# Expert phase: one more stage in the index pipeline, residual gather and output scatter reordered, start-up work redistributed between GpSimd and VectorE

A Trainium2 kernel in raw Bass, reviewed for correctness before it was run.

## The reference

~~~python
import numpy as np
import jax
import jax.numpy as jnp
def _softmax(x, axis=-1):
    return jax.nn.softmax(x, axis=axis)
def _gelu(x):
    return jax.nn.gelu(x, approximate=True)
def _silu(x):
    return jax.nn.silu(x)
def _sigmoid(x):
    return jax.nn.sigmoid(x)
def _layernorm(x, axis=-1, eps=1e-05):
    m = jnp.mean(x, axis=axis, keepdims=True)
    v = jnp.var(x, axis=axis, keepdims=True)
    return (x - m) / jnp.sqrt(v + eps)
def _scatter_add(tgt, idx, src, axis=0):
    return tgt.at[idx].add(src)
def _segment_sum(src, seg, n):
    return jax.ops.segment_sum(src, seg, n)
kernel_name = 'mk_gps_d1_gnn_r8_a27c6f'
def setup_inputs(seed: int=0):
    np.random.seed(seed)
    _w = jnp.asarray
    def _rec_inputs():
        import jax
        import jax.numpy as jnp
        _gk = jax.random.key(seed)
        x = -0.0002117 + 1 * jax.random.normal(jax.random.fold_in(_gk, 1), (12500, 256), jnp.float32)
        _s = jax.random.randint(jax.random.fold_in(_gk, 2), (100000,), 0, 12500, jnp.int32)
        _d = jax.random.randint(jax.random.fold_in(_gk, 3), (100000,), 0, 12500, jnp.int32)
        _loop = jnp.arange(12500, dtype=jnp.int32)
        src = jnp.concatenate([_s, _d, _loop])
        dst = jnp.concatenate([_d, _s, _loop])
        _o = jnp.argsort(dst, stable=True)
        src = src[_o]
        dst = dst[_o]
        edge_weight = jax.random.uniform(jax.random.fold_in(_gk, 12), (212500,), jnp.float32, 0.0, 1)
        return (x, src, dst, edge_weight)
    x, src, dst, edge_weight = _rec_inputs()
    def _L0_gnn_setup():
        import jax, jax.numpy as jnp
        import numpy as np
        N_NODES = 12500
        N_EDGES = 400000
        NFEAT = 256
        NHID = 256
        def _gcn_layer(x, W, b, edge_weight, edge_src, edge_dst):
            support = x @ W
            msgs = support[edge_src] * edge_weight[:, None]
            agg = jax.ops.segment_sum(msgs, edge_dst, num_segments=N_NODES)
            return agg + b
        key = jax.random.key(seed)
        ks = jax.random.split(key, 8)
        x = jax.random.normal(ks[0], (N_NODES, NFEAT), dtype=jnp.float32)
        W1 = jax.random.normal(ks[1], (NFEAT, NHID), dtype=jnp.float32) / np.sqrt(NFEAT)
        b1 = jax.random.normal(ks[2], (NHID,), dtype=jnp.float32) * 0.01
        W2 = jax.random.normal(ks[3], (NHID, NHID), dtype=jnp.float32) / np.sqrt(NHID)
        b2 = jax.random.normal(ks[4], (NHID,), dtype=jnp.float32) * 0.01
        edge_weight = jax.random.uniform(ks[5], (N_EDGES,), dtype=jnp.float32)
        edge_src = jax.random.randint(ks[6], (N_EDGES,), 0, N_NODES, dtype=jnp.int32)
        edge_dst = jax.random.randint(ks[7], (N_EDGES,), 0, N_NODES, dtype=jnp.int32)
        return {'x': x, 'W1': W1, 'b1': b1, 'W2': W2, 'b2': b2, 'edge_weight': edge_weight, 'edge_src': edge_src, 'edge_dst': edge_dst}
    _L0_gnn_all = _L0_gnn_setup()
    _L0_gnn_in = {k: v for k, v in _L0_gnn_all.items() if k in ('W1', 'b1', 'W2', 'b2')}
    del _L0_gnn_all
    def _L0_mix_setup():
        import jax, jax.numpy as jnp
        import numpy as np
        NHEAD = 8
        ATT_EPS = 1e-06
        LN_EPS = 1e-05
        def _layernorm(x, g, b):
            mu = jnp.mean(x, axis=-1, keepdims=True)
            var = jnp.mean(jnp.square(x - mu), axis=-1, keepdims=True)
            return (x - mu) * jax.lax.rsqrt(var + LN_EPS) * g + b
        key = jax.random.key(seed)
        ks = jax.random.split(key, 7)
        N, L, C = (4, 2048, 256)
        s = 1.0 / np.sqrt(C)
        return {'x': jax.random.normal(ks[0], (N, L, C), jnp.float32), 'Wq': jax.random.normal(ks[1], (C, C), jnp.float32) * s, 'Wk': jax.random.normal(ks[2], (C, C), jnp.float32) * s, 'Wv': jax.random.normal(ks[3], (C, C), jnp.float32) * s, 'Wm': jax.random.normal(ks[4], (C, C), jnp.float32) * s, 'W1': jax.random.normal(ks[5], (2 * C, 2 * C), jnp.float32) * (1.0 / np.sqrt(2 * C)), 'W2': jax.random.normal(ks[6], (2 * C, C), jnp.float32) * (1.0 / np.sqrt(2 * C)), 'g1': jnp.ones((C,), jnp.float32), 'b1': jnp.zeros((C,), jnp.float32), 'g2': jnp.ones((C,), jnp.float32), 'b2': jnp.zeros((C,), jnp.float32)}
    _L0_mix_all = _L0_mix_setup()
    _L0_mix_in = {k: v for k, v in _L0_mix_all.items() if k in ('Wq', 'Wk', 'Wv', 'Wm', 'W1', 'W2', 'g1', 'b1', 'g2', 'b2')}
    del _L0_mix_all
    def _L0_ffn_setup():
        import math
        import jax, jax.numpy as jnp
        import numpy as np
        CAPACITY_FACTOR = 1.25
        key = jax.random.key(seed)
        ks = jax.random.split(key, 5)
        B, L, D, F, E = (8, 1024, 256, 1024, 8)
        h = jax.random.normal(ks[0], (B, L, D), dtype=jnp.float32)
        gate_w = jax.random.normal(ks[1], (D, E), dtype=jnp.float32) * 0.02
        gate_b = jnp.zeros((E,), dtype=jnp.float32)
        w1 = jax.random.normal(ks[2], (E, D, F), dtype=jnp.float32) * (1.0 / math.sqrt(D))
        b1 = jnp.zeros((E, F), dtype=jnp.float32)
        w2 = jax.random.normal(ks[3], (E, F, D), dtype=jnp.float32) * (1.0 / math.sqrt(F))
        b2 = jnp.zeros((E, D), dtype=jnp.float32)
        return {'h': h, 'gate_w': gate_w, 'gate_b': gate_b, 'w1': w1, 'b1': b1, 'w2': w2, 'b2': b2}
    _L0_ffn_all = _L0_ffn_setup()
    _L0_ffn_in = {k: v for k, v in _L0_ffn_all.items() if k in ('gate_w', 'gate_b', 'w1', 'b1', 'w2', 'b2')}
    del _L0_ffn_all
    return {'x': x, 'src': src, 'dst': dst, 'edge_weight': edge_weight, 'L0_gnn_W1': _L0_gnn_in['W1'], 'L0_gnn_b1': _L0_gnn_in['b1'], 'L0_gnn_W2': _L0_gnn_in['W2'], 'L0_gnn_b2': _L0_gnn_in['b2'], 'L0_mix_Wq': _L0_mix_in['Wq'], 'L0_mix_Wk': _L0_mix_in['Wk'], 'L0_mix_Wv': _L0_mix_in['Wv'], 'L0_mix_Wm': _L0_mix_in['Wm'], 'L0_mix_W1': _L0_mix_in['W1'], 'L0_mix_W2': _L0_mix_in['W2'], 'L0_mix_g1': _L0_mix_in['g1'], 'L0_mix_b1': _L0_mix_in['b1'], 'L0_mix_g2': _L0_mix_in['g2'], 'L0_mix_b2': _L0_mix_in['b2'], 'L0_ffn_gate_w': _L0_ffn_in['gate_w'], 'L0_ffn_gate_b': _L0_ffn_in['gate_b'], 'L0_ffn_w1': _L0_ffn_in['w1'], 'L0_ffn_b1': _L0_ffn_in['b1'], 'L0_ffn_w2': _L0_ffn_in['w2'], 'L0_ffn_b2': _L0_ffn_in['b2']}
def reference(x, src, dst, edge_weight, L0_gnn_W1, L0_gnn_b1, L0_gnn_W2, L0_gnn_b2, L0_mix_Wq, L0_mix_Wk, L0_mix_Wv, L0_mix_Wm, L0_mix_W1, L0_mix_W2, L0_mix_g1, L0_mix_b1, L0_mix_g2, L0_mix_b2, L0_ffn_gate_w, L0_ffn_gate_b, L0_ffn_w1, L0_ffn_b1, L0_ffn_w2, L0_ffn_b2):
    import jax
    import jax.numpy as jnp
    def _L0_gnn_ref(x, W1, b1, W2, b2, edge_weight, edge_src, edge_dst):
        import jax, jax.numpy as jnp
        import numpy as np
        N_NODES = 12500
        N_EDGES = 400000
        NFEAT = 256
        NHID = 256
        def _gcn_layer(x, W, b, edge_weight, edge_src, edge_dst):
            support = x @ W
            msgs = support[edge_src] * edge_weight[:, None]
            agg = jax.ops.segment_sum(msgs, edge_dst, num_segments=N_NODES)
            return agg + b
        h = jax.nn.elu(_gcn_layer(x, W1, b1, edge_weight, edge_src, edge_dst))
        h = jax.nn.elu(_gcn_layer(h, W2, b2, edge_weight, edge_src, edge_dst))
        return h
    def _L0_mix_ref(x, Wq, Wk, Wv, Wm, W1, W2, g1, b1, g2, b2):
        import jax, jax.numpy as jnp
        import numpy as np
        NHEAD = 8
        ATT_EPS = 1e-06
        LN_EPS = 1e-05
        def _layernorm(x, g, b):
            mu = jnp.mean(x, axis=-1, keepdims=True)
            var = jnp.mean(jnp.square(x - mu), axis=-1, keepdims=True)
            return (x - mu) * jax.lax.rsqrt(var + LN_EPS) * g + b
        N, L, C = x.shape
        H = NHEAD
        D = C // H
        q = (x @ Wq).reshape(N, L, H, D)
        k = (x @ Wk).reshape(N, L, H, D)
        v = (x @ Wv).reshape(N, L, H, D)
        Q = jax.nn.elu(q) + 1.0
        K = jax.nn.elu(k) + 1.0
        v = v / L
        KV = jnp.einsum('nshd,nshv->nhdv', K, v)
        Z = 1.0 / (jnp.einsum('nlhd,nhd->nlh', Q, K.sum(axis=1)) + ATT_EPS)
        msg = jnp.einsum('nlhd,nhdv,nlh->nlhv', Q, KV, Z) * L
        msg = msg.reshape(N, L, C) @ Wm
        msg = _layernorm(msg, g1, b1)
        h = jnp.concatenate([x, msg], axis=-1) @ W1
        h = jax.nn.relu(h) @ W2
        msg = _layernorm(h, g2, b2)
        return x + msg
    def _L0_ffn_ref(h, gate_w, gate_b, w1, b1, w2, b2):
        import math
        import jax, jax.numpy as jnp
        import numpy as np
        CAPACITY_FACTOR = 1.25
        B, L, D = h.shape
        E = gate_w.shape[1]
        T = B * L
        C = max(1, math.ceil(CAPACITY_FACTOR * T / E))
        x = h.reshape(T, D)
        logits = x @ gate_w + gate_b
        probs = jax.nn.softmax(logits, axis=-1)
        idx = jnp.argmax(probs, axis=-1)
        prb = jnp.take_along_axis(probs, idx[:, None], axis=1)[:, 0]
        one_hot = jax.nn.one_hot(idx, E, dtype=jnp.float32)
        pos = (jnp.cumsum(one_hot, axis=0) * one_hot).sum(-1).astype(jnp.int32) - 1
        kept = pos < C
        pos_safe = jnp.where(kept, pos, C)
        buf = jnp.zeros((E, C, D), dtype=h.dtype).at[idx, pos_safe].set(x, mode='drop')
        hmid = jax.nn.relu(jnp.einsum('ecd,edf->ecf', buf, w1) + b1[:, None, :])
        ybuf = jnp.einsum('ecf,efd->ecd', hmid, w2) + b2[:, None, :]
        pos_g = jnp.minimum(pos, C - 1)
        y_tok = ybuf[idx, pos_g] * (prb * kept)[:, None]
        y = y_tok.reshape(B, L, D)
        y = jnp.nan_to_num(y, nan=0.0, posinf=10000.0, neginf=-10000.0)
        return y
    xn = _layernorm(x, axis=-1)
    x = x + _L0_gnn_ref(xn, L0_gnn_W1, L0_gnn_b1, L0_gnn_W2, L0_gnn_b2, edge_weight, src, dst) + _L0_mix_ref(xn[None], L0_mix_Wq, L0_mix_Wk, L0_mix_Wv, L0_mix_Wm, L0_mix_W1, L0_mix_W2, L0_mix_g1, L0_mix_b1, L0_mix_g2, L0_mix_b2)[0]
    x = x + _L0_ffn_ref(_layernorm(x, axis=-1)[None], L0_ffn_gate_w, L0_ffn_gate_b, L0_ffn_w1, L0_ffn_b1, L0_ffn_w2, L0_ffn_b2)[0]
    return x
_drawn_inputs = setup_inputs
def setup_inputs(seed=0):
    import zlib
    import numpy as np
    out = dict(_drawn_inputs(seed))
    spreads = {'L0_mix_g1': (1.0, 0.596),
     'L0_mix_b1': (0.0, 0.616),
     'L0_mix_g2': (1.0, 0.2),
     'L0_mix_b2': (0.0, 0.449),
     'L0_ffn_gate_b': (0.0, 0.491),
     'L0_ffn_b1': (0.0, 0.8),
     'L0_ffn_b2': (0.0, 0.8)}
    factors = {'L0_gnn_b1': 7.97,
     'L0_gnn_b2': 8.0,
     'L0_ffn_gate_w': 2.994,
     'L0_ffn_w1': 3.305,
     'L0_ffn_w2': 2.732}
    for name, (base, spread) in spreads.items():
        noise = np.random.default_rng([zlib.crc32(name.encode()), seed]).standard_normal(out[name].shape)
        drawn = base * np.exp(spread * noise) if base else spread * noise
        out[name] = jnp.asarray(drawn.astype(out[name].dtype))
    for name, factor in factors.items():
        out[name] = (out[name] * factor).astype(out[name].dtype)
    return out
~~~

## The kernel before

This version passed the check below.

Parts that the change does not touch are left out, as marked.

~~~python
import concourse.bass as bass
from concourse import mybir
from contextlib import ExitStack
import numpy as np
F32 = mybir.dt.float32
I32 = mybir.dt.int32
U8 = mybir.dt.uint8
ALU = mybir.AluOpType
ACT = mybir.ActivationFunctionType
AX = mybir.AxisListType
P = 128
N = 12500
D = 256
KD = D // P
E = 212500
GROUP = 4
TURN = 4
SUB = 2
BANKS = TURN // SUB
SLOTS = GROUP * TURN
TURNS = -(-E // (P * SLOTS))
NCH = TURNS * SLOTS
NT = TURNS
NP = NT * P
WIN = 64
LN_EPS = 1e-5
ATT_EPS = 1e-6
H = 8
HC = P // (D // H)
HD = D // H
KVW = P + HC
BANK = 512
KVS = P + 1
F1 = 512
NE = 8
F = 1024
FC = F // P
CAP = -(-5 * N // (4 * NE))
ROWS = -(-CAP // P) * P
TB = 256
TRASH = NE * ROWS
GROUPS = TRASH // P
HOT = 4
PB = 2
PSLOTS = 4
PAIR = 2
LAG = 8
UNITS = 2 * -(-N // (2 * P))
SPARE = UNITS * P
AGG = SPARE + WIN
TABLES = "natural_log_exp_and_others"
LOG_WIN = 6
LOG_TB = 8
LOG_SPARE = 3
LOG_P = 7
# ... lines 56 to 60 left out
def semaphores(nc, ctx, suffix=""):
    taken = []
    def sem(name):
        taken.append(nc.alloc_semaphore(name=f"{name}{suffix}"))
# ... lines 65 to 70 left out
class Memory:
    pass
def load_values(nc, engine, of, most):
    return nc.values_load_multi_w_load_instructions(of, engines=(engine,), min_val=0, max_val=most)[1]
def two_by_two(engine, loops, body, peeled=1):
# ... lines 76 to 83 left out
def prepare(nc, m):
    with ExitStack() as ctx:
        def sb(name, shape, dt):
            return ctx.enter_context(nc.sbuf_tensor(name, shape, dt))
# ... lines 88 to 148 left out
        with nc.Block("prepare") as block:
            @block.sync
            def _(sp):
# ... lines 152 to 162 left out
                for to, of in consts:
                    sp.dma_start(to, of).then_inc(consts_loaded, 16)
                sp.wait_ge(consts_loaded, 16 * len(consts))
            @block.scalar
            def _(act):
# ... lines 168 to 180 left out
                act.wait_ge(zero_set, 1)
                act.dma_start(m.xn[NP:NP + P, :], m.zeros[:, 0:D]).then_inc(pad_stored, 16)
                act.wait_ge(pad_stored, 16)
                for s in range(PSLOTS):
                    act.wait_ge(xn_stored[s], 16 * loops)
            @block.gpsimd
            def _(pool):
                nc.gpsimd.memset(m.zeros[:, :], 0.0).then_inc(zero_set, 1)
                nc.gpsimd.memset(m.ones[:, :], 1.0).then_inc(zero_set, 1)
                nc.gpsimd.iota(iota_i[:, :], [[1, WIN]], base=0, channel_multiplier=0).then_inc(iotas_done, 1)
                nc.gpsimd.iota(node_i[:, :], [[P, NT]], base=0, channel_multiplier=1).then_inc(iotas_done, 1)
                nc.gpsimd.iota(taken[:, :], [[0, 1]], base=(1 - LAG) * P, channel_multiplier=P).then_inc(taken_ready, 1)
                pool.wait_ge(zero_set, 2)
                nc.gpsimd.affine_select(out=m.ident[:, :], in_=m.zeros[:, 0:P], compare_op=ALU.not_equal, fill=1.0,
                                        base=0, pattern=[[-1, P]], channel_multiplier=1).then_inc(iotas_done, 1)
                nc.gpsimd.affine_select(out=m.upto[:, :], in_=m.ones[:, :], compare_op=ALU.is_ge, fill=0.0,
                                        base=0, pattern=[[1, P]], channel_multiplier=-1).then_inc(iotas_done, 1)
                pool.wait_ge(spans_done, 2)
                pool.dma_start(m.low_dram[:, :], low[:, :]).then_inc(spans_stored, 16)
                pool.dma_start(m.more_dram[:, :], more[:, :]).then_inc(spans_stored, 16)
                pool.wait_ge(spans_stored, 32)
                pool.dma_start(low_all[:, :],
                             m.low_dram.rearrange("(o t) g -> o (t g)", o=1).to_broadcast([P, TURNS * TURN])
# ... lines 204 to 289 left out
def gather(nc, m, layer, source, mixer, denser):
    with ExitStack() as ctx:
        def sb(name, shape, dt=F32):
            return ctx.enter_context(nc.sbuf_tensor(f"{name}{layer}", shape, dt))
        sem = semaphores(nc, ctx, layer)
        def ps(name, a, b):
            bank = ctx.enter_context(nc.psum_tensor(f"{name}{layer}", [P, BANK], F32))
            return bank[:, 0:a * b].rearrange("p (a b) -> p a b", a=a)
        def shared(name, one, two):
            bank = ctx.enter_context(nc.psum_tensor(f"{name}{layer}", [P, BANK], F32))
# ... lines 300 to 341 left out
        with nc.Block(f"gather{layer}") as block:
            @block.sync
            def _(sp):
# ... lines 345 to 349 left out
                def turn(i, u):
                    sp.wait_ge(rows_loaded[u][BANKS - 1], 16 * GROUP * SUB * i)
                    sp.dma_start(idx[:, u, :], m.in_src[bass.ds(2 * i + u, 1)].rearrange("o p c -> (o p) c")
                                 ).then_inc(idx_loaded[u], 16)
                    mix.free(sp, i - 1, u)
# ... lines 355 to 367 left out
                dense.sp_end(sp)
            @block.gpsimd
            def _(pool):
                with pool.Fori(0, loops) as i:
                    for u in range(2):
                        pool.wait_ge(idx_loaded[u], 16 * i + 16)
                        wait_apart(pool, rows_used[u], i + 1, m.pool_passed)
                        for k in range(SLOTS):
                            nc.gpsimd.indirect_dma_start(
                                out=rows[:, u, k, :], out_offset=None, in_=source,
                                in_offset=bass.IndirectOffsetOnAxis(ap=idx[:, u, k:k + 1], axis=0)
                            ).then_inc(rows_loaded[u][k // (GROUP * SUB)], 16)
            @block.vector
            def _(dve):
                def take(t, u):
                    nc.vector.tensor_copy(rel_now[:, u, :], m.dst_rel[:, bass.ds(t * SLOTS, SLOTS)]
                                          ).then_inc(rel_ready, 1)
                    nc.vector.tensor_copy(wgt_now[:, u, :], m.wgt[:, bass.ds(t * SLOTS, SLOTS)]
                                          ).then_inc(rel_ready, 1)
                    dve.wait_ge(rel_ready, 2 * t + 2)
# ... lines 388 to 393 left out
                def turn(i, u):
# ... lines 395 to 404 left out
                    dense.dve(dve, i, u, 2)
                    low = load_values(nc, mybir.EngineType.DVE, m.table[0:1, bass.ds(t, 1), 0:TURN], N - 1)
                    first, end = load_values(nc, mybir.EngineType.DVE, m.table[0:1, bass.ds(t, 1), TURN:TURN + 2], NP)
                    wait_apart(dve, summed, t + 1, m.passed)
                    for g in range(TURN):
# ... lines 410 to 445 left out
            def _(pe):
# ... lines 447 to 449 left out
                def turn(i, u):
                    t = 2 * i + u
                    first, end = load_values(nc, mybir.EngineType.PE, m.table[0:1, bass.ds(t, 1), TURN:TURN + 2], NP)
                    mix.pe(pe, i, u, 0)
                    if not before_first(i, u, 1):
# ... lines 455 to 476 left out
def dense_first(nc, m, sb, sem, ps, shared):
# ... lines 478 to 495 left out
    def copy_nodes(act, j, u, n):
        nc.scalar.copy(nodes[:, :, :], m.agg[:, :, bass.ds(n * P, P)]).then_inc(nodes_ready, 1)
    def product(pe, j, u):
        pe.wait_ge(nodes_ready, 2 * j + (u + 1))
# ... lines 500 to 518 left out
    def store(sp, j, u, n):
        sp.wait_ge(h_ready, 2 * j + (u + 1))
        sp.dma_start(m.h1[bass.ds(n * P, P), :], h[:, u, :]).then_inc(h_stored[u], 16)
    def due(i, u):
        return not before_first(i, u, LAG)
# ... lines 524 to 604 left out
def keys_values(nc, m, sb, sem, ps, shared):
# ... lines 606 to 613 left out
    values = sb("values", [P, KD, KVS])
    turned = ps("kv_turned", KD, P)
    proj = [ps(f"kv_proj{n}_", 1, D) for n in range(2)]
    total = ps("kv_total", KD, KVS)
# ... lines 618 to 630 left out
    def load(sp, t, u):
        sp.dma_start(tile[:, u, :], m.xn[bass.ds(t * P, P), :]).then_inc(tile_loaded[u], 16)
    def load_weights(sp):
        for to, of in ((w_k, m.in_w_k), (w_v, m.in_w_v)):
            sp.dma_start(to[:, :, :], of.rearrange("(k p) n -> p k n", p=P)).then_inc(weights_loaded, 16)
    def free(sp, i, u):
        sp.wait_ge(tile_turned, 2 * i + (u + 1))
    def pe_begin(pe):
        pe.wait_ge(weights_loaded, 32)
        nc.tensor.matmul(total[:, :, :], m.ident[:, :], m.zeros[:, :].rearrange("p (k n) -> p k n", k=KD),
                         start=True, stop=False)
    def pe(pe, i, u, place):
        t = 2 * i + u
        if place == 0:
            pe.wait_ge(tile_loaded[u], 16 * i + 16)
            for h in range(KD):
                last = nc.tensor.transpose(turned[:, h, :], tile[:, u, h * P:(h + 1) * P], m.ident[:, :])
            last.then_inc(tile_turned, 1)
        if place == 1:
# ... lines 650 to 659 left out
    def pe_end(pe):
        nc.tensor.matmul(total[:, :, :], m.ident[:, :], m.zeros[:, :].rearrange("p (k n) -> p k n", k=KD),
                         start=False, stop=True).then_inc(total_done, 1)
    def dve(dve, i, u, place):
# ... lines 664 to 671 left out
    def act(act, i, u, place):
# ... lines 673 to 675 left out
        act.wait_ge(tile_turned, t + 1)
        nc.scalar.copy(xt[:, :, :], turned[:, :, :]).then_inc(xt_ready, 1)
        act.wait_ge(projected, t + 1)
        nc.scalar.copy(values[:, :, 0:P], proj[1][:, 0, :].rearrange("p (k n) -> p k n", k=KD)).then_inc(values_ready, 1)
        nc.scalar.copy(values[:, :, P:KVS],
                       m.valid[:, bass.ds(t, 1)].rearrange("p (o n) -> p o n", o=1).to_broadcast([P, KD, 1])
                       ).then_inc(values_ready, 1)
        act.wait_ge(k_min_ready, t + 1)
# ... lines 684 to 702 left out
def attend(nc, m, sb, sem, ps, shared):
# ... lines 704 to 713 left out
    hidden = sb("hidden", [P, F1 // P, P])
    scaled = sb("scaled", [P, D])
    result = sb("result", [P, 2, D])
    stats = sb("stats", [P, 2, 6])
    mv = sb("mv", [P, 2, 2])
# ... lines 719 to 759 left out
    def load(sp, t, u):
        sp.dma_start(tile[:, u, :], m.xn[bass.ds(t * P, P), :]).then_inc(tile_loaded[u], 16)
    def free(sp, i, u):
        sp.wait_ge(base_ready, 2 * i + (u + 1))
    def store(sp, i, u):
        t = 2 * i + u
        sp.wait_ge(mixed, t + 1)
        sp.dma_start(m.mix[bass.ds(t * P, P), :], result[:, u, :]).then_inc(stored[u], 16)
        sp.wait_ge(stored[u], 16 * i + 16)
        sp.sem_inc(result_free[u], 1)
# ... lines 770 to 796 left out
    def pe(pe, i, u, place):
# ... lines 798 to 815 left out
        if place == 4:
# ... lines 817 to 822 left out
            for o in range(F1 // P):
                for k in range(2 * KD):
                    of = xt[:, u, k, :] if k < KD else norm_t[:, k - KD, :]
                    last = nc.tensor.matmul(hidden_ps[:, o, :], m.w_1[:, k, o * P:(o + 1) * P], of,
                                            start=(k == 0), stop=(k == 2 * KD - 1))
            last.then_inc(hidden_done, 1)
# ... lines 829 to 857 left out
    def output(dve, t, u):
        inverse_sd(dve, t, 1)
        normalise(dve, scaled[:, :], 1).then_inc(scaled_ready, 1)
        dve.wait_ge(scaled_ready, 2 * t + 1)
        nc.vector.tensor_tensor(scaled[:, :], scaled[:, :], m.ln2_gh[:, :], ALU.mult).then_inc(scaled_ready, 1)
        dve.wait_ge(scaled_ready, 2 * t + 2)
        nc.vector.tensor_tensor(result[:, u, :], result[:, u, :], scaled[:, :], ALU.add).then_inc(mixed, 1)
    def dve_begin(dve):
        min_query(dve, 0)
    def dve(dve, i, u, place):
# ... lines 868 to 885 left out
        if place == 2:
# ... lines 887 to 891 left out
            dve.sem_inc(m.passed, 1)
            nc.vector.tensor_tensor(result[:, u, :], tile[:, u, :], m.ln2_b[:, :], ALU.add).then_inc(base_ready, 1)
            inverse_sd(dve, t, 0)
            normalise(dve, msg[:, :], 0).then_inc(normed_ready, 1)
# ... lines 896 to 939 left out
def dense_second(nc, m, sb, sem, ps, shared):
# ... lines 941 to 947 left out
    exps = sb("exps", [P, D])
    x2 = sb("x2_now", [P, 2, D])
    xf = sb("xf_rows", [P, 2, D])
    xf_t = sb("xf_t", [P, KD, P])
# ... lines 952 to 981 left out
    LN_STEPS = 4
# ... lines 983 to 986 left out
    def copy_nodes(act, j, u, n):
        nc.scalar.copy(nodes[:, :, :], m.agg[:, :, bass.ds(n * P, P)]).then_inc(nodes_ready, 1)
    def exponential(act, j, u):
        act.wait_ge(pre_ready, count(j, u) + 1)
# ... lines 991 to 1024 left out
    def residual(dve, j, u, fresh):
# ... lines 1026 to 1036 left out
        dve.wait_ge(parts_ready, 2 * c + 2)
        nc.vector.tensor_tensor(x2[:, u, :], mix_in[:, u, :], exps[:, :], ALU.add).then_inc(x2_ready, 1)
        dve.wait_ge(x2_ready, c + 1)
        nc.vector.bn_stats(stats[:, :], x2[:, u, :]).then_inc(ln_step, 1)
        wait_apart(dve, ln_step, LN_STEPS * c + 1, m.passed)
        nc.vector.bn_aggr(mv[:, :], stats[:, :]).then_inc(ln_step, 1)
        dve.wait_ge(ln_step, LN_STEPS * c + 2)
        nc.vector.tensor_scalar(var[:, :], mv[:, 1:2], LN_EPS, None, ALU.add).then_inc(var_ready, 1)
    def normalise(dve, j, u, fresh):
# ... lines 1046 to 1055 left out
        dve.wait_ge(ln_step, LN_STEPS * c + 4)
        nc.vector.tensor_scalar(xf[:, u, :], x2[:, u, :], mv[:, 0:1], inv_sd[:, :], ALU.subtract, ALU.mult
                                ).then_inc(xf_ready, 1)
    def take_logits(dve, j, u, n):
        dve.wait_ge(logits_done, count(j, u) + 1)
        nc.vector.tensor_tensor(m.logits[:, bass.ds(n, 1), :], logit_ps[:, :, :],
                                m.gate_b[:, :].rearrange("p (o e) -> p o e", o=1), ALU.add).then_inc(logits_ready, 1)
    def load(sp, j, u, n, fresh):
        if not fresh:
            sp.wait_ge(x2_ready, count(j, u) - 1)
        sp.dma_start(x_in[:, u, :], m.x[bass.ds(n * P, P), :]).then_inc(x_loaded[u], 16)
        sp.dma_start(mix_in[:, u, :], m.mix[bass.ds(n * P, P), :]).then_inc(mix_loaded[u], 16)
    def store(sp, j, u, n):
        sp.wait_ge(x2_ready, count(j, u) + 1)
        sp.dma_start(m.x2[bass.ds(n * P, P), :], x2[:, u, :]).then_inc(x2_stored[u], 16)
        sp.dma_start(m.out[bass.ds(n * P, P), :], x2[:, u, :]).then_inc(x2_stored[u], 16)
        sp.wait_ge(xf_ready, count(j, u) + 1)
        sp.dma_start(m.xf[bass.ds(n * P, P), :], xf[:, u, :]).then_inc(xf_stored[u], 16)
    def since(i, u, turns):
        return not before_first(i, u, turns)
# ... lines 1076 to 1202 left out
def load_expert(sp, m, e, u):
    one = slice(e, e + 1) if isinstance(e, int) else bass.ds(e, 1)
    sp.dma_start(m.w1[u][:, :, :], m.w_e1[one].rearrange("o (k p) f -> p (o k) f", p=P)).then_inc(m.weights_loaded[u], 16)
    sp.dma_start(m.w2[u][:, :, :], m.w_e2[one].rearrange("o (k p) f -> p (o k) f", p=P)).then_inc(m.weights_loaded[u], 16)
    sp.dma_start(m.b1[u][:, :], m.in_b_e1[:, one, :].rearrange("p o f -> p (o f)")).then_inc(m.weights_loaded[u], 16)
    sp.dma_start(m.b2[u][:, :], m.in_b_e2[one, :].to_broadcast([P, D])).then_inc(m.weights_loaded[u], 16)
def route(nc, m):
    with ExitStack() as ctx:
        def sb(name, shape, dt=F32):
            return ctx.enter_context(nc.sbuf_tensor(name, shape, dt))
        sem = semaphores(nc, ctx)
        def ps(name):
            bank = ctx.enter_context(nc.psum_tensor(name, [P, BANK], F32))
            return bank[:, 0:HALF * NE].rearrange("p (j e) -> p j e", e=NE)
        HALF = NT // 2
# ... lines 1218 to 1246 left out
        left_f = sb("left_f", [P, NE])
        spare_i = sb("spare_i", [P, NT], I32)
        spare_f = sb("spare_f", [P, NT])
        blocks_i = sb("blocks_i", [1, NE], I32)
# ... lines 1251 to 1254 left out
        slot_ps = ctx.enter_context(nc.psum_tensor("slot_ps", [P, BANK], F32))[:, 0:2 * P].rearrange(
# ... lines 1256 to 1266 left out
        step = sem("route_step")
        def by_tile(of):
            return of.rearrange("p (j o) -> p j o", o=1).to_broadcast([P, NT, NE])
        def by_expert(of):
            return of.rearrange("p (o e) -> p o e", o=1).to_broadcast([P, NT, NE])
        with nc.Block("route") as block:
            @block.gpsimd
            def _(pool):
                nc.gpsimd.iota(left_i[:, :], [[-1, NE]], base=NE, channel_multiplier=0).then_inc(iotas, 1)
                nc.gpsimd.iota(spare_i[:, :], [[P, NT]], base=TRASH, channel_multiplier=1).then_inc(iotas, 1)
                nc.gpsimd.iota(place_i[:, :], [[1, P]], base=0, channel_multiplier=0).then_inc(iotas, 1)
                nc.gpsimd.iota(m.spare_i[:, :], [[0, GROUPS * P // TB], [P, TB // P]], base=0, channel_multiplier=1).then_inc(iotas, 1)
            @block.sync
            def _(sp):
# ... lines 1281 to 1312 left out
            def _(dve):
# ... lines 1314 to 1322 left out
                nc.vector.tensor_copy(left_f[:, :], left_i[:, :])
                nc.vector.tensor_copy(spare_f[:, :], spare_i[:, :])
                nc.vector.tensor_copy(place[:, :], place_i[:, :])
                link(nc.vector.tensor_scalar(m.spare_i[:, :], m.spare_i[:, :], LOG_SPARE, None, ALU.arith_shift_right))
                link(nc.vector.tensor_scalar(spare_row[:, :], m.spare_i[:, :], float(N + 1), None, ALU.add))
                nc.vector.tensor_scalar(m.spare_i[:, :], spare_row[:, :], -1.0, None, ALU.add)
                link(nc.vector.memset(one[:, :], 1.0))
                dve.wait_ge(exps_ready, 1)
# ... lines 1331 to 1383 left out
                                                  ALU.mult, ALU.add))
                nc.vector.tensor_copy(m.blocks[0:1, :, 1], blocks_end[:, :])
                link(nc.vector.tensor_tensor(m.blocks[0:1, :, 0], blocks_end[:, :], blocks_f[:, :], ALU.subtract))
                dve.wait_ge(slots_added, UNITS)
                link(nc.vector.scalar_tensor_tensor(empty[:, :], slot_ps[:, 0, :], 0.0, spare_row[:, :],
                                                    ALU.is_equal, ALU.mult))
                link(nc.vector.scalar_tensor_tensor(slot_f[:, :], slot_ps[:, 0, :], -1.0, empty[:, :],
                                                    ALU.add, ALU.add))
                nc.vector.tensor_copy(m.slot_i[:, :], slot_f[:, :])
                link(nc.vector.tensor_copy(m.slot_prob[:, :], slot_ps[:, 1, :]))
def experts(nc, m):
    with ExitStack() as ctx:
        def sb(name, shape, dt=F32):
            return ctx.enter_context(nc.sbuf_tensor(name, shape, dt))
        sem = semaphores(nc, ctx)
        def ps(name, n):
            return ctx.enter_context(nc.psum_tensor(name, [P, BANK], F32))[:, 0:n]
        TT = TB // P
        tokens = sb("tokens", [P, TT, D])
        tokens_t = sb("tokens_t", [P, KD, TB])
        hidden = sb("e_hidden", [P, FC, TB])
        y = sb("y", [P, TT, D])
        scaled = sb("y_scaled", [P, TT, D])
        result = sb("y_result", [P, TT, D])
        x2 = sb("x2_of_tokens", [P, TT, D])
        finite = sb("finite", [P, TT, D], U8)
        nan = sb("nan", [P, TT, D], U8)
        zeros = sb("y_zeros", [P, TT, D])
        prob = sb("prob_now", [P, TT])
        fetch_i = sb("fetch_i", [P, TT], I32)
        next_i = sb("next_i", [P, TT], I32)
        target_i = sb("target_i", [P, TT], I32)
        turn_ps = ps("e_turn_ps", KD * TB).rearrange("p (k n) -> p k n", k=KD)
        HB = 4
        hidden_ps = [ps(f"e_hidden_ps{f}", TB) for f in range(HB)]
        y_ps = [ps(f"y_ps{tt}", D) for tt in range(TT)]
        assert N + (TB >> LOG_SPARE) <= UNITS * P
        tokens_loaded = sem("tokens_loaded")
        turned = sem("e_turned")
        tokens_t_ready = sem("tokens_t_ready")
        hidden_done = sem("e_hidden_done")
        by_act = sem("hidden_by_act")
        by_dve = sem("hidden_by_dve")
        y_done = sem("y_done")
        y_taken = sem("y_taken")
        indices = sem("indices_moved")
        x2_gathered = sem("x2_gathered")
        y_scaled = sem("y_scaled_ready")
        prob_ready = sem("prob_ready")
        masks = sem("masks")
        result_ready = sem("result_ready")
        out_scattered = sem("out_scattered")
        out_free = sem("out_free")
        setup = sem("experts_setup")
        def bounds(engine, e):
            return [engine.value_load(m.blocks[0:1, bass.ds(e, 1), k], min_val=0, max_val=NE * ROWS // TB)
                    for k in range(2)]
        def slots_of(of, e, n, first):
            at = (e * (ROWS // P) + (n - first) * TT).with_bounds(min_val=0, max_val=GROUPS - TT)
            return of[:, bass.ds(at, TT)]
        def blocks_of(engine, ii, u, body):
            e = 2 * ii + u
            first, end = bounds(engine, e)
            with engine.Fori(first, end) as n:
                body(e, u, ii, n, first)
            return end
        def each(engine, body):
            with engine.Fori(0, NE // 2) as ii:
                for u in range(2):
                    blocks_of(engine, ii, u, body)
        with nc.Block("experts") as block:
            @block.gpsimd
            def _(pool):
                def pass_on(n):
                    nc.gpsimd.tensor_copy(target_i[:, :], next_i[:, :]).then_inc(indices, 1)
                    wait_apart(pool, indices, 3 * n + 1, m.pool_passed)
                    nc.gpsimd.tensor_copy(next_i[:, :], fetch_i[:, :]).then_inc(indices, 1)
                    wait_apart(pool, indices, 3 * n + 2, m.pool_passed)
                def fetch():
                    for tt in range(TT):
                        nc.gpsimd.indirect_dma_start(
                            out=tokens[:, tt, :], out_offset=None, in_=m.xf,
                            in_offset=bass.IndirectOffsetOnAxis(ap=fetch_i[:, tt:tt + 1], axis=0)
                        ).then_inc(tokens_loaded, 16)
                def move(n):
                    for tt in range(TT):
                        nc.gpsimd.indirect_dma_start(
                            out=x2[:, tt, :], out_offset=None, in_=m.x2,
                            in_offset=bass.IndirectOffsetOnAxis(ap=target_i[:, tt:tt + 1], axis=0)
                        ).then_inc(x2_gathered, 16)
                    wait_apart(pool, result_ready, n + 1, m.pool_passed)
                    for tt in range(TT):
                        nc.gpsimd.indirect_dma_start(
                            out=m.out, out_offset=bass.IndirectOffsetOnAxis(ap=target_i[:, tt:tt + 1], axis=0),
                            in_=result[:, tt, :], in_offset=None).then_inc(out_scattered, 16)
                    pool.wait_ge(out_scattered, (n + 1) * (16 * TT))
                    pool.sem_inc(out_free, 1)
                def block_of(e, u, ii, n, first):
                    wait_apart(pool, turned, n + 1, m.pool_passed)
                    pass_on(n)
                    nc.gpsimd.tensor_copy(fetch_i[:, :], slots_of(m.slot_i, e, n, first)).then_inc(indices, 1)
                    wait_apart(pool, indices, 3 * n + 3, m.pool_passed)
                    fetch()
                    move(n)
                nc.gpsimd.tensor_copy(fetch_i[:, :], m.spare_i[:, 0:TT]).then_inc(setup, 1)
                nc.gpsimd.tensor_copy(next_i[:, :], m.spare_i[:, 0:TT]).then_inc(setup, 1)
                nc.gpsimd.memset(zeros[:, :, :], 0.0).then_inc(setup, 1)
                pool.wait_ge(setup, 3)
                pool.sem_inc(m.pool_passed, 1)
                with pool.Fori(0, NE // 2) as ii:
                    for u in range(2):
                        blocks_of(pool, ii, u, block_of)
                first, end = bounds(pool, NE - 1)
                wait_apart(pool, turned, end + 1, m.pool_passed)
                pass_on(end)
                nc.gpsimd.tensor_copy(fetch_i[:, :], m.spare_i[:, 0:TT]).then_inc(indices, 1)
                wait_apart(pool, indices, 3 * end + 3, m.pool_passed)
                fetch()
                move(end)
                pass_on(end + 1)
                move(end + 1)
            @block.sync
            def _(sp):
                with sp.Fori(0, NE // 2 - 1) as ii:
                    for u in range(2):
                        first, end = bounds(sp, 2 * ii + u)
                        wait_apart(sp, y_scaled, (end + 1) * TT, m.sp_passed)
                        load_expert(sp, m, 2 * ii + (2 + u), u)
            @block.tensor
            def _(pe):
                def turn(n):
                    pe.wait_ge(tokens_loaded, (n + 1) * (16 * TT))
                    for j in range(TT):
                        for h in range(KD):
                            last = nc.tensor.transpose(turn_ps[:, h, j * P:(j + 1) * P],
                                                       tokens[:, j, h * P:(h + 1) * P], m.ident[:, :])
                    last.then_inc(turned, 1)
                def block_of(e, u, ii, n, first):
                    pe.wait_ge(m.weights_loaded[u], 64 * ii + 64)
                    pe.wait_ge(tokens_t_ready, n + 1)
                    for f in range(FC):
                        if f >= HB:
                            pe.wait_ge(by_dve if f % 2 else by_act, n * (FC // 2) + ((f - HB) // 2 + 1))
                        for k in range(KD):
                            last = nc.tensor.matmul(hidden_ps[f % HB], m.w1[u][:, k, f * P:(f + 1) * P],
                                                    tokens_t[:, k, :], start=(k == 0), stop=(k == KD - 1))
                        last.then_inc(hidden_done, 1)
                    turn(n + 1)
                    pe.wait_ge(y_taken, n * TT + TT)
                    for tt in range(TT):
                        for f in range(FC):
                            if tt == 0 and f in (0, FC - 2):
                                have = (n * (FC // 2)) + (FC // 2 - 1 if f == 0 else FC // 2)
                                pe.wait_ge(by_act, have)
                                pe.wait_ge(by_dve, have)
                            last = nc.tensor.matmul(y_ps[tt], hidden[:, f, tt * P:(tt + 1) * P], m.w2[u][:, f, :],
                                                    start=(f == 0), stop=(f == FC - 1))
                        last.then_inc(y_done, 1)
                pe.sem_inc(turned, 1)
                turn(0)
                each(pe, block_of)
            @block.scalar
            def _(act):
                def copy(n):
                    act.wait_ge(turned, n + 2)
                    nc.scalar.copy(tokens_t[:, :, :], turn_ps[:, :, :]).then_inc(tokens_t_ready, 1)
                def block_of(e, u, ii, n, first):
                    for f in range(0, FC, 2):
                        act.wait_ge(hidden_done, n * FC + (f + 1))
                        nc.scalar.activation(hidden[:, f, :], hidden_ps[f % HB], ACT.Relu, bias=m.b1[u][:, f:f + 1]
                                             ).then_inc(by_act, 1)
                    copy(n + 1)
                copy(0)
                each(act, block_of)
            @block.vector
            def _(dve):
                def finish(n):
                    wait_apart(dve, out_free, n + 1, m.passed)
                    wait_apart(dve, y_scaled, (n + 1) * TT, m.passed)
                    now = result[:, :, :]
                    nc.vector.tensor_scalar(now, scaled[:, :, :], -1e4, 1e4, ALU.max, ALU.min)
                    nc.vector.tensor_scalar(finite[:, :, :], scaled[:, :, :], 0.0, 0.0, ALU.mult, ALU.is_equal)
                    nc.vector.tensor_tensor(nan[:, :, :], scaled[:, :, :], scaled[:, :, :],
                                            ALU.not_equal).then_inc(masks, 1)
                    wait_apart(dve, masks, 3 * n + 1, m.passed)
                    nc.vector.copy_predicated(now, finite[:, :, :], scaled[:, :, :]).then_inc(masks, 1)
                    wait_apart(dve, masks, 3 * n + 2, m.passed)
                    nc.vector.copy_predicated(now, nan[:, :, :], zeros[:, :, :]).then_inc(masks, 1)
                    dve.wait_ge(masks, 3 * n + 3)
                    dve.sem_inc(m.passed, 1)
                    dve.wait_ge(x2_gathered, 16 * TT * (n + 2))
                    nc.vector.tensor_tensor(now, now, x2[:, :, :], ALU.add).then_inc(result_ready, 1)
                def block_of(e, u, ii, n, first):
                    wait_apart(dve, y_scaled, (n + 1) * TT, m.passed)
                    nc.vector.tensor_copy(prob[:, :], slots_of(m.slot_prob, e, n, first)).then_inc(prob_ready, 1)
                    for f in range(1, FC, 2):
                        dve.wait_ge(hidden_done, n * FC + (f + 1))
                        nc.vector.tensor_scalar(hidden[:, f, :], hidden_ps[f % HB], m.b1[u][:, f:f + 1], 0.0,
                                                ALU.add, ALU.max).then_inc(by_dve, 1)
                    finish(n)
                    for tt in range(TT):
                        dve.wait_ge(y_done, n * TT + (tt + 1))
                        nc.vector.tensor_tensor(y[:, tt, :], y_ps[tt], m.b2[u][:, :], ALU.add).then_inc(y_taken, 1)
                    wait_apart(dve, prob_ready, n + 1, m.passed)
                    for tt in range(TT):
                        dve.wait_ge(y_taken, (n + 1) * TT + (tt + 1))
                        last = nc.vector.tensor_scalar(scaled[:, tt, :], y[:, tt, :], prob[:, tt:tt + 1], None,
                                                       ALU.mult)
                        last.then_inc(y_scaled, 1)
                dve.sem_inc(y_taken, TT)
                dve.wait_ge(setup, 3)
                dve.sem_inc(m.passed, 1)
                nc.vector.memset(scaled[:, :, :], 0.0).then_inc(y_scaled, TT)
                nc.vector.memset(result[:, :, :], 0.0).then_inc(result_ready, 1)
                each(dve, block_of)
                first, end = bounds(dve, NE - 1)
                finish(end)
def program(nc, ins, out, scratch):
    m = Memory()
    (m.x, m.in_src, m.in_dst, m.in_dst_rows, m.in_wgt, m.in_w_g1, m.in_b_g1, m.in_w_g2, m.in_b_g2,
     m.in_w_q, m.in_w_k, m.in_w_v, m.in_w_m, m.in_w_1, m.in_w_2, m.in_ln1_g, m.in_ln1_b, m.in_ln2_g, m.in_ln2_b,
     m.in_gate_w, m.in_gate_b, m.w_e1, m.in_b_e1, m.w_e2, m.in_b_e2) = ins
    m.out = out
    m.xn = scratch("xn", [NP + P, D], F32)
    m.h1 = scratch("h1", [UNITS * P, D], F32)
    m.mix = scratch("mix", [NP, D], F32)
    m.x2 = scratch("x2", [UNITS * P, D], F32)
    m.xf = scratch("xf", [UNITS * P, D], F32)
    m.low_dram = scratch("low_dram", [TURNS, TURN], I32)
    m.more_dram = scratch("more_dram", [TURNS, 2], I32)
    with ExitStack() as ctx:
        def sb(name, shape, dt=F32):
            return ctx.enter_context(nc.sbuf_tensor(name, shape, dt))
        m.passed = ctx.enter_context(nc.semaphore("passed"))
        m.pool_passed = ctx.enter_context(nc.semaphore("pool_passed"))
        m.pe_passed = ctx.enter_context(nc.semaphore("pe_passed"))
        m.sp_passed = ctx.enter_context(nc.semaphore("sp_passed"))
        m.act_passed = ctx.enter_context(nc.semaphore("act_passed"))
        m.weights_loaded = [ctx.enter_context(nc.semaphore(f"weights_loaded{u}")) for u in range(2)]
        m.wgt = sb("wgt", [P, NCH + SLOTS])
        m.dst_rel = sb("dst_rel", [P, NCH + SLOTS])
        m.table = sb("table", [1, TURNS, TURN + 2], I32)
        m.again = sb("again", [1, 2], I32)
        m.cols = sb("cols", [P, WIN])
# ... lines 1628 to 1630 left out
        m.ones = sb("ones", [P, P])
        m.zeros = sb("zeros", [P, KD * KVS])
        m.valid = sb("valid", [P, NT])
        m.w_q = sb("w_q", [P, KD, D])
# ... lines 1635 to 1647 left out
        with ExitStack() as agg_ctx:
            m.agg = agg_ctx.enter_context(nc.sbuf_tensor("agg", [P, KD, AGG], F32))
# ... lines 1650 to 1654 left out
        m.b2 = [sb(f"b2_{u}", [P, D]) for u in range(2)]
        m.slot_i = sb("slot_token", [P, GROUPS], I32)
        m.slot_prob = sb("slot_prob", [P, GROUPS])
        m.spare_i = sb("spare_row_i", [P, GROUPS], I32)
        route(nc, m)
        experts(nc, m)
def kernel(x, src, dst, edge_weight, L0_gnn_W1, L0_gnn_b1, L0_gnn_W2, L0_gnn_b2, L0_mix_Wq, L0_mix_Wk, L0_mix_Wv,
# ... lines 1662 to 1688 left out
    ins = [nc.dram_tensor(k, v.shape, mybir.dt.from_np(v.dtype), kind="ExternalInput").ap() for k, v in arrays.items()]
    out = nc.dram_tensor("out", (UNITS * P, D), F32, kind="ExternalOutput").ap()
    def scratch(name, shape, dt):
        return nc.dram_tensor(name, shape, dt, kind=SCRATCH_KIND).ap()
    program(nc, ins, out, scratch)
    return run(nc, [arrays], core_ids=[0]).results[0]["out"][:N]
SCRATCH_KIND = "Internal"
~~~

## The change

The change takes the residual gather and the output scatter further off the critical path of the expert loop. A fourth index tile, `last_i`, delays the scatter by one more trip, so that each trip first scatters a finished result and then gathers the `x2` rows for the next result. The index copies now run before the wait on `turned`, so the token gather can be issued as soon as the transposes release `tokens`. The zero fill of `y_zeros` moves from GpSimd to VectorE, and `result_ready` starts at 2 to cover the extra trip.

~~~diff
--- before.py
+++ after.py
@@ -1410,8 +1410,9 @@
         nan = sb("nan", [P, TT, D], U8)
         zeros = sb("y_zeros", [P, TT, D])
         prob = sb("prob_now", [P, TT])
         fetch_i = sb("fetch_i", [P, TT], I32)
+        last_i = sb("last_i", [P, TT], I32)
         next_i = sb("next_i", [P, TT], I32)
         target_i = sb("target_i", [P, TT], I32)
         turn_ps = ps("e_turn_ps", KD * TB).rearrange("p (k n) -> p k n", k=KD)
         HB = 4
@@ -1453,56 +1454,59 @@
                     blocks_of(engine, ii, u, body)
         with nc.Block("experts") as block:
             @block.gpsimd
             def _(pool):
-                def pass_on(n):
+                def pass_on(n, of):
                     nc.gpsimd.tensor_copy(target_i[:, :], next_i[:, :]).then_inc(indices, 1)
-                    wait_apart(pool, indices, 3 * n + 1, m.pool_passed)
-                    nc.gpsimd.tensor_copy(next_i[:, :], fetch_i[:, :]).then_inc(indices, 1)
-                    wait_apart(pool, indices, 3 * n + 2, m.pool_passed)
-                def fetch():
+                    wait_apart(pool, indices, 4 * n + 1, m.pool_passed)
+                    nc.gpsimd.tensor_copy(next_i[:, :], last_i[:, :]).then_inc(indices, 1)
+                    wait_apart(pool, indices, 4 * n + 2, m.pool_passed)
+                    nc.gpsimd.tensor_copy(last_i[:, :], fetch_i[:, :]).then_inc(indices, 1)
+                    wait_apart(pool, indices, 4 * n + 3, m.pool_passed)
+                    nc.gpsimd.tensor_copy(fetch_i[:, :], of).then_inc(indices, 1)
+                    wait_apart(pool, indices, 4 * n + 4, m.pool_passed)
+                def fetch(n):
+                    wait_apart(pool, turned, n + 1, m.pool_passed)
                     for tt in range(TT):
                         nc.gpsimd.indirect_dma_start(
                             out=tokens[:, tt, :], out_offset=None, in_=m.xf,
                             in_offset=bass.IndirectOffsetOnAxis(ap=fetch_i[:, tt:tt + 1], axis=0)
                         ).then_inc(tokens_loaded, 16)
                 def move(n):
-                    for tt in range(TT):
-                        nc.gpsimd.indirect_dma_start(
-                            out=x2[:, tt, :], out_offset=None, in_=m.x2,
-                            in_offset=bass.IndirectOffsetOnAxis(ap=target_i[:, tt:tt + 1], axis=0)
-                        ).then_inc(x2_gathered, 16)
                     wait_apart(pool, result_ready, n + 1, m.pool_passed)
                     for tt in range(TT):
                         nc.gpsimd.indirect_dma_start(
                             out=m.out, out_offset=bass.IndirectOffsetOnAxis(ap=target_i[:, tt:tt + 1], axis=0),
                             in_=result[:, tt, :], in_offset=None).then_inc(out_scattered, 16)
+                    for tt in range(TT):
+                        nc.gpsimd.indirect_dma_start(
+                            out=x2[:, tt, :], out_offset=None, in_=m.x2,
+                            in_offset=bass.IndirectOffsetOnAxis(ap=next_i[:, tt:tt + 1], axis=0)
+                        ).then_inc(x2_gathered, 16)
                     pool.wait_ge(out_scattered, (n + 1) * (16 * TT))
                     pool.sem_inc(out_free, 1)
+                    wait_apart(pool, x2_gathered, (n + 1) * (16 * TT), m.pool_passed)
                 def block_of(e, u, ii, n, first):
-                    wait_apart(pool, turned, n + 1, m.pool_passed)
-                    pass_on(n)
-                    nc.gpsimd.tensor_copy(fetch_i[:, :], slots_of(m.slot_i, e, n, first)).then_inc(indices, 1)
-                    wait_apart(pool, indices, 3 * n + 3, m.pool_passed)
-                    fetch()
+                    pass_on(n, slots_of(m.slot_i, e, n, first))
+                    fetch(n)
                     move(n)
-                nc.gpsimd.tensor_copy(fetch_i[:, :], m.spare_i[:, 0:TT]).then_inc(setup, 1)
-                nc.gpsimd.tensor_copy(next_i[:, :], m.spare_i[:, 0:TT]).then_inc(setup, 1)
-                nc.gpsimd.memset(zeros[:, :, :], 0.0).then_inc(setup, 1)
+                    wait_apart(pool, tokens_loaded, (n + 1) * (16 * TT), m.pool_passed)
+                for of in (fetch_i, last_i, next_i):
+                    nc.gpsimd.tensor_copy(of[:, :], m.spare_i[:, 0:TT]).then_inc(setup, 1)
                 pool.wait_ge(setup, 3)
                 pool.sem_inc(m.pool_passed, 1)
                 with pool.Fori(0, NE // 2) as ii:
                     for u in range(2):
                         blocks_of(pool, ii, u, block_of)
                 first, end = bounds(pool, NE - 1)
-                wait_apart(pool, turned, end + 1, m.pool_passed)
-                pass_on(end)
-                nc.gpsimd.tensor_copy(fetch_i[:, :], m.spare_i[:, 0:TT]).then_inc(indices, 1)
-                wait_apart(pool, indices, 3 * end + 3, m.pool_passed)
-                fetch()
+                pass_on(end, m.spare_i[:, 0:TT])
+                fetch(end)
                 move(end)
-                pass_on(end + 1)
+                wait_apart(pool, tokens_loaded, (end + 1) * (16 * TT), m.pool_passed)
+                pass_on(end + 1, m.spare_i[:, 0:TT])
                 move(end + 1)
+                pass_on(end + 2, m.spare_i[:, 0:TT])
+                move(end + 2)
             @block.sync
             def _(sp):
                 with sp.Fori(0, NE // 2 - 1) as ii:
                     for u in range(2):
@@ -1557,9 +1561,9 @@
                 each(act, block_of)
             @block.vector
             def _(dve):
                 def finish(n):
-                    wait_apart(dve, out_free, n + 1, m.passed)
+                    wait_apart(dve, out_free, n + 2, m.passed)
                     wait_apart(dve, y_scaled, (n + 1) * TT, m.passed)
                     now = result[:, :, :]
                     nc.vector.tensor_scalar(now, scaled[:, :, :], -1e4, 1e4, ALU.max, ALU.min)
                     nc.vector.tensor_scalar(finite[:, :, :], scaled[:, :, :], 0.0, 0.0, ALU.mult, ALU.is_equal)
@@ -1590,12 +1594,13 @@
                         last = nc.vector.tensor_scalar(scaled[:, tt, :], y[:, tt, :], prob[:, tt:tt + 1], None,
                                                        ALU.mult)
                         last.then_inc(y_scaled, 1)
                 dve.sem_inc(y_taken, TT)
-                dve.wait_ge(setup, 3)
+                nc.vector.memset(result[:, :, :], 0.0).then_inc(result_ready, 2)
+                nc.vector.memset(zeros[:, :, :], 0.0).then_inc(setup, 1)
+                nc.vector.memset(scaled[:, :, :], 0.0).then_inc(y_scaled, TT)
+                dve.wait_ge(setup, 4)
                 dve.sem_inc(m.passed, 1)
-                nc.vector.memset(scaled[:, :, :], 0.0).then_inc(y_scaled, TT)
-                nc.vector.memset(result[:, :, :], 0.0).then_inc(result_ready, 1)
                 each(dve, block_of)
                 first, end = bounds(dve, NE - 1)
                 finish(end)
 def program(nc, ins, out, scratch):
~~~

## The check

The check is the build for the chip, then a run in the instruction-level simulator with its race detector on. The run must end, and the outputs must be finite and agree with the reference within bounds. The ways it can end:

A. it passes
B. a data race: two accesses to the same memory (SBUF, PSUM or DRAM) that nothing orders, a PSUM bank conflict among them
C. a semaphore race: a wait that different increments can meet, or an increment or clear that is not ordered with a wait and can change what the wait sees
D. deadlock or hang: instructions wait on each other for ever, whether the build finds the cycle, the simulator stops, or the run times out
E. NaN or inf turns up in an output or on the way
F. wrong values: finite, but they differ from the reference by more than the check allows
G. a read of memory that was never written or still holds another tile's data, or an access out of bounds
H. the build refuses the kernel: no space, an operand or instruction that the hardware rules do not allow, or a check of the builder such as low-precision accumulation
I. the chip stops the program with an error

## The review, before the run

**Index pipeline.** After `pass_on(k, …)` the tiles hold fetch = B_k, last = B_{k-1}, next = B_{k-2}, target = B_{k-3}, with spare rows before block 0. `finish(n)` works on `scaled` from block n-1. It waits `x2_gathered` at 32(n+2), which is the gather of `move(n+1)`, where `next_i` = B_{n-1}. Its result is scattered by `move(n+2)`, where `target_i` = B_{n-1}. Rows match.

**`result`.** The memset adds 2, and `finish(k)` brings `result_ready` to k+3. `move(n)` waits n+1, so it needs `finish(n-2)`; moves 0 and 1 scatter zeros to spare rows. `finish(n)` waits `out_free` at n+2, so `move(n+1)` has drained the previous result before it is overwritten. Safe.

**`x2`.** `finish(k)` reads the gather of `move(k+1)`. The next gather is in `move(k+2)`, behind `result_ready` ≥ k+3, which means `finish(k)` is complete. Safe.

**Index tiles under DMA.** `target_i` is protected by the `out_scattered` wait and `next_i` by the new `x2_gathered` wait. `fetch_i` is protected by the new `tokens_loaded` wait after each block and after `fetch(end)`. `indices` rises by four per `pass_on`, and the waits are 4n+1 to 4n+4. Safe.

**`tokens`.** `fetch(n)` still waits `turned` at n+1 before overwriting. Safe.

**Progress.** `finish(n)` needs `move(n+1)`. That needs `turn(n)`, issued in PE block n-1, and `finish(n-1)`, which is earlier on VectorE. PE's `turn(n+1)` itself waits only for `fetch(n+1)`; the products before it in PE block n also need ReLUs of block n on ScalarE and VectorE, and VectorE issues its own before `finish(n)`. There is no cycle.

**Tail.** `move(end)`, `move(end+1)` and `move(end+2)` scatter B_{end-3}, B_{end-2} and B_{end-1}. The last needs `result_ready` = end+3, which `finish(end)` supplies. `finish(end)` needs `out_free` = end+2 and `x2_gathered` = 32(end+2), both from `move(end+1)`. The extra last gather reads spare rows and is awaited.

**Space and numerics.** `last_i` adds 8 bytes per partition. No arithmetic changes, and the result goes through the same clamp and masks.

**`setup`: least trusted.** Before, all three increments came from GpSimd: two index copies and the memset of `zeros`. VectorE only waited. Now GpSimd contributes three copies through `for of in (fetch_i, last_i, next_i)`. VectorE adds a fourth through `nc.vector.memset(zeros[:, :, :], 0.0).then_inc(setup, 1)`.

VectorE's wait was raised to `dve.wait_ge(setup, 4)`, which is the full total and sound. GpSimd still has `pool.wait_ge(setup, 3)`. Three can now be reached by the three copies, or by two copies plus the VectorE memset.

Nothing orders that memset against GpSimd's wait, since VectorE waits on GpSimd only afterwards. In the second case the unfinished copy is the last one, into `next_i`. `next_i` is also the first tile that `pass_on(0)` reads, in `tensor_copy(target_i[:, :], next_i[:, :])`.

Program order on GpSimd is no cover. The Trainium skill's "GPSIMD Engine Reference" says that an instruction's completion does not hold back the next Pool instruction. The kernel itself places a wait between every dependent pair of copies.

By likely timing the race resolves well. The copies move two elements per partition, while VectorE first runs a 512-element memset of `result` and then one of `zeros`. The numbers would probably be right. A detector that asks which increments can satisfy the wait should still reject it. Every other semaphore visible in this block has one incrementing engine; `by_act` and `by_dve` are kept apart. Two sound forms are a wait of 4 on GpSimd or a separate semaphore for `zeros`.

**`zeros` itself.** It is written and read on VectorE behind `setup` ≥ 4. Safe.

Chances: A 0.15, B 0.07, C 0.71, D 0.02, E 0.01, F 0.01, G 0.01, H 0.01, I 0.01

Forecast: C

## The result

The version failed with a semaphore race.

~~~text
SemaphoreRace: Pool (I-15673) waits for semaphore $123 experts_setup >= 3, which can be met by Pool (I-15669) (incremented it to 1), Pool (I-15670) (incremented it to 2), Pool (I-15671) (incremented it to 3) and also by Pool (I-15669) (incremented it to 1), Pool (I-15670) (incremented it to 2), DVE (I-16546) (incremented it to 4): on hardware the wait may pass after either.
~~~

## The repair

A later version passed the same check. Against the failing version:

~~~diff
--- before.py
+++ after.py
@@ -1430,18 +1430,19 @@
         indices = sem("indices_moved")
         x2_gathered = sem("x2_gathered")
         y_scaled = sem("y_scaled_ready")
         prob_ready = sem("prob_ready")
         masks = sem("masks")
         result_ready = sem("result_ready")
         out_scattered = sem("out_scattered")
         out_free = sem("out_free")
         setup = sem("experts_setup")
+        zeros_set = sem("zeros_set")
         def bounds(engine, e):
             return [engine.value_load(m.blocks[0:1, bass.ds(e, 1), k], min_val=0, max_val=NE * ROWS // TB)
                     for k in range(2)]
         def slots_of(of, e, n, first):
             at = (e * (ROWS // P) + (n - first) * TT).with_bounds(min_val=0, max_val=GROUPS - TT)
             return of[:, bass.ds(at, TT)]
         def blocks_of(engine, ii, u, body):
             e = 2 * ii + u
             first, end = bounds(engine, e)
@@ -1590,21 +1591,21 @@
                         nc.vector.tensor_tensor(y[:, tt, :], y_ps[tt], m.b2[u][:, :], ALU.add).then_inc(y_taken, 1)
                     wait_apart(dve, prob_ready, n + 1, m.passed)
                     for tt in range(TT):
                         dve.wait_ge(y_taken, (n + 1) * TT + (tt + 1))
                         last = nc.vector.tensor_scalar(scaled[:, tt, :], y[:, tt, :], prob[:, tt:tt + 1], None,
                                                        ALU.mult)
                         last.then_inc(y_scaled, 1)
                 dve.sem_inc(y_taken, TT)
                 nc.vector.memset(result[:, :, :], 0.0).then_inc(result_ready, 2)
-                nc.vector.memset(zeros[:, :, :], 0.0).then_inc(setup, 1)
+                nc.vector.memset(zeros[:, :, :], 0.0).then_inc(zeros_set, 1)
                 nc.vector.memset(scaled[:, :, :], 0.0).then_inc(y_scaled, TT)
-                dve.wait_ge(setup, 4)
+                dve.wait_ge(zeros_set, 1)
                 dve.sem_inc(m.passed, 1)
                 each(dve, block_of)
                 first, end = bounds(dve, NE - 1)
                 finish(end)
 def program(nc, ins, out, scratch):
     m = Memory()
     (m.x, m.in_src, m.in_dst, m.in_dst_rows, m.in_wgt, m.in_w_g1, m.in_b_g1, m.in_w_g2, m.in_b_g2,
      m.in_w_q, m.in_w_k, m.in_w_v, m.in_w_m, m.in_w_1, m.in_w_2, m.in_ln1_g, m.in_ln1_b, m.in_ln2_g, m.in_ln2_b,
      m.in_gate_w, m.in_gate_b, m.w_e1, m.in_b_e1, m.w_e2, m.in_b_e2) = ins
~~~

## Which parts matter

Each of these was run through the same check:

- only the part of the repair at lines 1439 to 1439 (from `def bounds(engine, e):`) of the failing version: failed with a semaphore race, as before

## Why

The fault is one semaphore, `setup`, raised by two engines and waited on by one of them for less than the total.

After the change there are four increments of `setup`, each by 1.
- Three are GpSimd copies from `for of in (fetch_i, last_i, next_i):`, each ending in `.then_inc(setup, 1)`.
- The fourth is on VectorE: `nc.vector.memset(zeros[:, :, :], 0.0).then_inc(setup, 1)`.

There are two waits. VectorE has `dve.wait_ge(setup, 4)`, which needs all four increments and is unambiguous. GpSimd still has `pool.wait_ge(setup, 3)`, meant for its own three copies. The wait sees only a count, not which increments made it up.

The tool's message lists the two ways. In the first, I-15669, I-15670 and I-15671 raise `experts_setup` to 1, 2 and 3. These are the three Pool copies, and counted in loop order the third writes `next_i`. In the second, the first two copies are joined by DVE I-16546, the memset of `zeros`, which is VectorE's only increment of this semaphore.

The message says that DVE incremented to 4. In the simulated run the memset therefore came last and the wait was met as intended. The tool objects because nothing forces that order. VectorE's path to the memset passes only `dve.sem_inc(y_taken, TT)` and the memset of `result`, and neither waits on GpSimd. VectorE's own wait on `setup` stands after its increment.

In the version before, all three increments came from GpSimd and VectorE only waited, so three increments could mean only one thing. Moving the fill of `zeros` to VectorE brought in the second source.

The repair has three lines.
- `zeros_set = sem("zeros_set")` creates a semaphore. Run alone, it failed with the same semaphore race, as it must, since no instruction used it.
- `.then_inc(zeros_set, 1)` on the memset of `zeros` removes the second source. `setup` then has exactly three increments, all from GpSimd, and `pool.wait_ge(setup, 3)` can be met in one way only.
- `dve.wait_ge(zeros_set, 1)` replaces the wait on `setup` for 4. That total could no longer be reached, so keeping the old wait would leave VectorE waiting for ever (not run). The new wait also still orders the memset of `zeros` before its use in `copy_predicated`.

By the code, all three lines are needed together; the last two without the first name a semaphore that does not exist. Those combinations were not run.

This is a cure rather than a silencing. VectorE had no further need to wait for the GpSimd copies, because it reads none of the index tiles. The two initialisations are independent, and each now has its own count.

These lines are the whole difference to a version that passed. The new order of scatter and gather, and `result_ready` starting at 2, do not touch `setup` and have no part in this failure; the deeper index pipeline has one only through the added copy into `last_i`, which also raises `setup`. Raising the GpSimd wait to 4 would also leave one way to meet it, but would make GpSimd wait for VectorE without need (not run).

The evidence does not settle whether the failing version's outputs would have been right.

## On a chip

Harm is possible in principle but not shown: if the wait passed early and `pass_on(0)` copied a `next_i` not yet written, `target_i` would hold stray row indices, and `move(0)` would scatter zeros to those rows of `m.out`. By the code this is unlikely, because VectorE must first finish two memsets of 512 elements per partition while GpSimd makes copies of two. The Trainium skill's "GPSIMD Engine Reference" warns of reads from partitions that a different core wrote, whereas this copy stays within each core's own partitions, so nothing shown proves a wrong result.

## The review in hindsight

The review named the fault and chose the right letter. The deciding step was to count `setup` by engine: "Three can now be reached by the three copies, or by two copies plus the VectorE memset." It then checked that "Nothing orders that memset against GpSimd's wait, since VectorE waits on GpSimd only afterwards." The tool printed the same two sets, and the repair is the second of the two forms the review offered.

One argument was stronger than its support. "Program order on GpSimd is no cover" rests on a skill page whose stated hazard is a read of partitions that a different core wrote. The copy from `next_i` to `target_i` goes partition to partition, so each core reads what it wrote itself. That passage does not show a stale read here. The letter did not depend on it, since the wait is ambiguous whatever the data does.

## What to carry to other kernels

When an initialisation moves from one engine to another, recount every semaphore it increments: list the increments by engine and compare their total with each wait. A wait for fewer than the total is ambiguous if increments from two engines that nothing orders can each complete it, even when the simulated order is the intended one. Raising one waiter to the new total does not repair another waiter left at the old one. A separate semaphore for each producing engine removed the ambiguity here.
